# A change to a kernel

A Trainium2 kernel in raw Bass. Each change is traced through the code before it is run; then its result is given, and at the end why.

## The inputs

From the reference program:

~~~python
kernel_name = 'mk_gnn_resnorm_d4_gnn_r32_1c2ccd'
~~~

The reference program's inputs, by name, type and shape:

~~~text
x: float32 [50000, 64]
src: int32 [50000]
dst: int32 [50000]
edge_type_8: int32 [50000]
edge_weight1: float32 [50000, 1]
L1_gnn_W: float32 [8, 64, 64]
L2_gnn_eW1: float32 [129, 128]
L2_gnn_eb1: float32 [128]
L2_gnn_eW2: float32 [128, 128]
L2_gnn_eb2: float32 [128]
L2_gnn_nW1: float32 [192, 128]
L2_gnn_nb1: float32 [128]
L2_gnn_nW2: float32 [128, 64]
L2_gnn_nb2: float32 [64]
L3_gnn_W1: float32 [64, 64]
L3_gnn_b1: float32 [64]
L3_gnn_W2: float32 [64, 64]
L3_gnn_b2: float32 [64]
L3_gnn_W_emb: float32 [64, 64]
L3_gnn_b_emb: float32 [64]
~~~

## The kernel

This version passes the check below. Parts that the changes do not touch are left out, as marked.

~~~python
import itertools
import numpy as np
import concourse.bass as bass
from concourse import mybir
from contextlib import ExitStack
F32 = mybir.dt.float32
F16 = mybir.dt.float16
BF16 = mybir.dt.bfloat16
I32 = mybir.dt.int32
U16 = mybir.dt.uint16
ALU = mybir.AluOpType
ACT = mybir.ActivationFunctionType
AX = mybir.AxisListType
P = 128
N = 50000
D = 64
HID = 128
REL = 8
QUAD = 4
QUADS = 98
ROUNDS = QUADS // 2
QE = QUAD * P
FULLQ = N // QE
RESTQ = N - FULLQ * QE
T = QUADS * QUAD
NR = P * T
PADKEY = NR - 1
CH = 28
CHUNKS = T // CH
CROUNDS = CHUNKS // 2
CW = CH * D
# ... lines 32 to 37 left out
GS = 16
GROUPS = 49
STEPS = GS * GROUPS
BL = 8
BH = 49
BANKS = 49
RING = 4
SLOTS = 8
UNIT = 28
# ... lines 47 to 50 left out
HELD = 128
# ... lines 52 to 55 left out
XR = 8
ROWPARTS = 7
ROWS = T * D // ROWPARTS
EARLY = 5
LAG_STORE = 6
STORED = (7, 7, 7, 7, 7, 7, 4, 2, 1)
KS = STEPS // 7
# ... lines 63 to 70 stand in the diff
    return [slice(a, min(a + PIECE, count)) for a in range(0, count, PIECE)]
def flip128(nc, out, a, ident):
    return nc.tensor.matmul(out, a, ident, is_transpose=True, start=True, stop=True)
def clear(nc, sems):
# ... lines 75 to 79 left out
def rounds(eng, count, body, alone=1):
# ... lines 81 to 87 left out
def prepare(nc, K, src, dst, rel, ew, x, xp):
    with ExitStack() as ctx:
        def sb(name, shape, dt=F32):
            return ctx.enter_context(nc.sbuf_tensor(f"pre_{name}", shape, dt))
        sems = []
        def sem(name):
            sems.append(ctx.enter_context(nc.semaphore(f"pre_{name}")))
            return sems[-1]
# ... lines 96 to 107 left out
        s_weights = K["semaphore"]("weights")
# ... lines 109 to 117 left out
        def _(pool):
            nc.gpsimd.memset(K["ident"][:, :], 0.0).then_inc(s_const, 1)
# ... lines 120 to 216 left out
class Sorter:
    def __init__(self, nc, K, label, order, name, payload, listing):
        self.nc, self.K, self.label, self.order = nc, K, label, order
        self.listing, self.payload = listing, payload
        self.low, self.high = flat(K["low_" + name]), flat(K["high_" + name])
        self.s = {}
    def sem(self, name):
        if name not in self.s:
            self.s[name] = self.K["semaphore"](f"order_{name}")
        return self.s[name]
# ... lines 227 to 289 left out
    def hots(self, t0, count, hot_h, hot_l):
        nc, digit = self.nc, self.K["iotab"]
        part = slice(t0, t0 + count)
# ... lines 293 to 322 left out
        nc, K = self.nc, self.K
# ... lines 324 to 329 left out
        self.nc.tensor.matmul(self.p_s[0:BH, 0:1], self.K["after"][0:BH, 0:BH], self.row[:, :],
                              start=True, stop=True).then_inc(self.sem("base"), 1)
    def dve_starts(self, dve):
        nc, K = self.nc, self.K
# ... lines 334 to 352 left out
        nc, K = self.nc, self.K
# ... lines 354 to 371 left out
        nc, K = self.nc, self.K
# ... lines 373 to 386 left out
    def dve_table(self, dve):
        nc, K, order = self.nc, self.K, self.order
# ... lines 389 to 398 left out
        for half in range(2):
            dve.wait_ge(self.sem("pj"), half + 1)
            part = slice(half * T, (half + 1) * T)
# ... lines 402 to 436 left out
        self.step(dve, nc.vector.tensor_copy(order["table"][:, :], self.steps_i[:, :]))
        self.step(dve, nc.vector.tensor_scalar(order["table"][:, :], order["table"][:, :], HELD - 1, None,
                                               ALU.bitwise_and))
        self.step(dve, nc.vector.tensor_scalar(order["table"][:, :], order["table"][:, :], 6, None,
                                               ALU.logical_shift_left))
        self.step(dve, nc.vector.tensor_scalar(self.within[:, :], self.within[:, :], 22, None,
                                               ALU.logical_shift_left))
        nc.vector.tensor_tensor(order["table"][:, :], self.within[:, :], order["table"][:, :], ALU.bitwise_or
                                ).then_inc(self.sem("steps"), 1)
    def dve_payload(self, dve):
        nc, K, place = self.nc, self.K, self.place
# ... lines 448 to 474 left out
    def dve_unit(self, dve, u):
        nc = self.nc
        s_pos = self.sem("pos")
        part = slice(u * UNIT, (u + 1) * UNIT)
# ... lines 479 to 515 left out
    def pe_lookup(self, pe, q):
# ... lines 517 to 521 left out
        for j in range(QUAD):
            t = q * QUAD + j
            at = (t % UNIT) * 2 * BL
# ... lines 525 to 544 left out
def order_sources(nc, K, sort, x, y):
    with ExitStack() as ctx:
        def sb(name, shape, dt=F32):
            return ctx.enter_context(nc.sbuf_tensor(f"s_{name}", shape, dt))
        def ps(name, shape):
            return ctx.enter_context(nc.psum_tensor(f"s_{name}", shape, F32))
        def sem(name):
            return sort.sem(name)
        HC = CH // 2
# ... lines 554 to 558 left out
        NX = 4
# ... lines 560 to 572 left out
        rows = sb("rows", [9, HID])
        which = sb("which", [9, 3])
        centre = sb("centre", [P, REL])
        s_bias = sem("bias")
# ... lines 577 to 586 left out
        s_xout = [sem(f"xout{h}") for h in range(NX)]
        s_put = K["slots_dma"]
        before = K["landed"]()
# ... lines 590 to 618 left out
        def _(dve):
# ... lines 620 to 648 left out
            for q in range(QUADS):
# ... lines 650 to 658 left out
                if q >= 8 and q % 3 == 2 and scaled < HCHUNKS:
# ... lines 660 to 665 left out
                    scale = K["dis"][:, c * HC:(c + 1) * HC]
# ... lines 667 to 685 left out
            step(nc.vector.tensor_tensor(wemb[:, :], wemb[:, :], K["ident"][:, :], ALU.add))
# ... lines 687 to 693 left out
            step(nc.vector.tensor_reduce(which[:, :], K["ident"][0:9, 0:9].rearrange("p (b a) -> p b a", a=3), AX.X,
                                         ALU.add))
# ... lines 696 to 740 left out
def stair_pass(nc, label, K, order, column, source, sums, fresh=None, sort=None, extra=None, turned=None,
               start=None, scale=None, rows=None, normed=None, conv=None, finish=None):
    with ExitStack() as ctx:
        def sb(name, shape, dt=F32):
            return ctx.enter_context(nc.sbuf_tensor(f"{label}_{name}", shape, dt))
        def ps(name, shape):
            return ctx.enter_context(nc.psum_tensor(f"{label}_{name}", shape, F32))
        sems = []
        def sem(name):
            sems.append(ctx.enter_context(nc.semaphore(f"stair_{name}")))
            return sems[-1]
        msgs = sb("msgs", [P, HELD * D])
# ... lines 753 to 757 left out
        spare = [ps(f"spare{n}", [P, 512]) for n in range(3)]
        s_land = K["slots_dma"]
        before = K["landed"]()
# ... lines 761 to 767 left out
        s_group = sem("group")
# ... lines 769 to 788 left out
            s_list = sem("list")
            s_index = sem("index")
# ... lines 791 to 796 left out
        if rows is not None:
            s_begun = sem("begun")
            if start is not None:
                s_rows = [sem(f"rows{c}") for c in range(ROWPARTS)]
                begin = start.rearrange("(p t) f -> p (t f)", p=P)
        elif start is not None:
            first = [sb(f"first{r}", [P, 512]) for r in range(RING)]
            s_first = [sem(f"first{r}") for r in range(RING)]
            s_begun = sem("begun")
            begin = start.rearrange("(p t) f -> p (t f)", p=P)
        if turned is not None:
# ... lines 808 to 810 left out
            s_turned = sem("turned")
# ... lines 812 to 824 left out
        if conv is not None:
            weights, bias, y_out = conv
            y_to = y_out.rearrange("(p t) f -> p (t f)", p=P) if y_out is not None else None
            flat_x = [[msgs[:, (h * len(weights) + n) * 512:(h * len(weights) + n + 1) * 512]
                       for n in range(len(weights))] for h in range(2)]
            p_x = spare[1:1 + len(weights)] if finish is not None else [spare[1]]
            p_x2 = [p_x, [ring[:, 1024:1536], ring[:, 1536:2048]]] if finish is not None else [[spare[1]], [spare[2]]]
            p_o = [ring[:, h * 512:(h + 1) * 512] for h in range(2)]
# ... lines 833 to 835 left out
            s_value = sem("value")
            s_y = sem("y")
            s_yout = sem("yout")
        if finish is not None:
# ... lines 840 to 844 left out
            NC = 6
            sq = [msgs[:, base + h * 512:base + (h + 1) * 512] for h in range(2)]
            var = [sb(f"var{h}", [P, BL]) for h in range(2)]
            std = [sb(f"std{h}", [P, BL]) for h in range(2)]
            rstd = [sb(f"rstd{h}", [P, BL]) for h in range(NC)]
            s_xin = [sem(f"xin{n}") for n in range(XB)]
            s_odd = sem("odd")
            s_sq = sem("sq")
            s_var = sem("var")
            s_std = sem("std")
            s_rstd = sem("rstd")
        def bank(m, count=1):
            return rows[:, m * 512:(m + count) * 512]
        def of_nodes(ap):
            return ap.rearrange("p (t f) -> p t f", f=D)
        inner = ctx.enter_context(ExitStack())
# ... lines 861 to 890 stand in the diff
                pool.wait_ge(s_index, 1)
            for i in range(T):
                if i >= HELD and i % SLOTS == 0:
                    pool.wait_ge(s_room, (i - HELD) // SLOTS + 1)
                if i >= SLOTS:
                    pool.wait_ge(s_land[i % SLOTS], before + 16 * (i // SLOTS))
                pool.indirect_dma_start(
                    out=msgs[:, (i % HELD) * D:(i % HELD + 1) * D], out_offset=None, in_=source,
                    in_offset=bass.IndirectOffsetOnAxis(ap=order["index"][column][:, i:i + 1], axis=0)
                ).then_inc(s_land[i % SLOTS], 16)
            if finish is not None:
                for m in range(BANKS):
                    pool.wait_ge(s_rstd, m + 1)
# ... lines 904 to 914 stand in the diff
                sp.dma_start(entry[:, :, :].rearrange("p t c -> p (t c)"),
                             fresh.rearrange("(p t) c -> p (t c)", p=P)).then_inc(s_list, 16)
            if rows is not None and start is not None:
                for c in range(ROWPARTS):
                    if c == EARLY and fresh is not None:
                        sp.wait_ge(s_keys, 2)
                    sp.dma_start(rows[:, c * ROWS:(c + 1) * ROWS], begin[:, c * ROWS:(c + 1) * ROWS]
                                 ).then_inc(s_rows[c], 16)
# ... lines 923 to 925 left out
            for b in range(BATCHES):
                if HELD // SLOTS <= b + 1 < BATCHES:
                    used = sp.value_load(order["used"][0:1, b + 1 - HELD // SLOTS:b + 2 - HELD // SLOTS],
                                         min_val=1, max_val=GROUPS)
                    sp.wait_ge(s_group, used)
# ... lines 931 to 934 left out
                if turned is not None and b == 12:
                    sp.wait_ge(s_keyt, 2)
                    sp.dma_start(turned.rearrange("(k s) e -> s k e", k=7), keyt[:, :, :]).then_inc(s_turned, 16)
            if turned is not None:
                sp.wait_ge(s_turned, 16)
            if conv is not None:
                ends = list(itertools.accumulate(STORED))
                stores = 0
                def store(m, count):
                    sp.wait_ge(s_y, m + count)
                    if finish is None:
                        sp.dma_start(y_to[:, m * 512:(m + count) * 512], bank(m, count)).then_inc(s_yout, 16)
                        return 1
                    to_full = full[0:LASTP * T, :].rearrange("(p t) f -> p (t f)", p=LASTP)
                    part = slice(m * 512, (m + count) * 512)
                    sp.dma_start(to_full[0:112, part], bank(m, count)[0:112, :]).then_inc(s_yout, 16)
                    sp.dma_start(to_full[112:LASTP, part], bank(m, count)[112:LASTP, :]).then_inc(s_yout, 16)
                    last = min((m + count) * BL, LASTT) - m * BL
                    if last > 0:
                        sp.dma_start(full[LASTP * T + m * BL:LASTP * T + m * BL + last, :].rearrange(
                            "(a t) f -> a (t f)", a=1), bank(m, count)[LASTP:P, 0:last * D]).then_inc(s_yout, 16)
                        return 3
                    return 2
                for n in range(BANKS + LAG_STORE):
                    if finish is not None and n + XB < BANKS:
                        sp.wait_ge(s_pflip, n + 1)
                        sp.dma_start(x_held[n % XB][:, :], x_from[:, (n + XB) * 512:(n + XB + 1) * 512]
                                     ).then_inc(s_xin[n % XB], 16)
                    if n + 1 - LAG_STORE in ends:
# ... lines 964 to 980 stand in the diff
            nc.vector.tensor_copy(nodes[:, 0:P], K["iota"][:, 0:P]).then_inc(s_nodes, 1)
            if fresh is not None:
                nc.vector.tensor_tensor(tiles_of[:, :], K["iota"][0:PART, :], order["keys"][0:PART, :], ALU.subtract
# ... lines 984 to 993 left out
                for half in range(2):
                    dve.wait_ge(s_pkeys, half + 1)
                    part = slice(half * T, (half + 1) * T)
                    nc.vector.scalar_tensor_tensor(out=order["keys"][:, part], in0=order["keys"][:, part],
                                                   scalar=float(-P), in1=spare[1 + half][:, 0:T],
                                                   op0=ALU.mult, op1=ALU.add).then_inc(s_keys, 1)
                dve.wait_ge(s_keys, 2)
            dve.wait_ge(s_nodes, 1)
            for g in range(GROUPS):
                if g >= 2:
                    dve.wait_ge(s_group, g - 1)
# ... lines 1005 to 1045 left out
            if conv is not None:
                def variance_of(m):
                    dve.wait_ge(s_sq, m + 1)
                    nc.vector.tensor_reduce(var[m % 2][:, :], of_nodes(sq[m % 2]), AX.X, ALU.add).then_inc(s_var, 1)
                def inverse_of(m):
                    dve.wait_ge(s_std, m + 1)
                    if m >= NC:
                        dve.wait_ge(s_y, m - NC + 1)
                    nc.vector.reciprocal(rstd[m % NC][:, :], std[m % 2][:, :]).then_inc(s_rstd, 1)
                for m in range(BANKS):
                    h = m % 2
                    if finish is not None and h == 0 and m + 1 < BANKS:
                        dve.wait_ge(s_pflip, m + 2)
                        nc.vector.tensor_copy(flat_x[1][1], p_x2[1][1][:, :]).then_inc(s_odd, 1)
                    dve.wait_ge(s_prod, m + 1)
                    nc.vector.tensor_tensor(of_nodes(bank(m)), of_nodes(p_o[h]), bc(bias.unsqueeze(1), [P, BL, D]),
                                            ALU.add).then_inc(s_value, 1)
                    if finish is None:
                        dve.wait_ge(s_value, m + 1)
                        nc.vector.scalar_tensor_tensor(out=of_nodes(bank(m)), in0=of_nodes(bank(m)), scalar=0.0,
                                                       in1=bc(K["dinv"][:, m * BL:(m + 1) * BL].unsqueeze(2), [P, BL, D]),
                                                       op0=ALU.max, op1=ALU.mult).then_inc(s_y, 1)
# ... lines 1068 to 1070 left out
                    if m >= 2:
                        variance_of(m - 2)
                if finish is not None:
                    inverse_of(BANKS - 3)
# ... lines 1075 to 1087 stand in the diff
            for r in range(RING):
                mm = nc.tensor.matmul(ring[:, r * 512:(r + 1) * 512], blank[:, 0:P], blank[:, :], start=True, stop=True)
            if begins:
                mm.then_inc(s_begun, 1)
            if fresh is not None:
                pe.wait_ge(s_code, 1)
                for c in range(QUAD):
                    mm = flip128(nc, spare[0][0:PART, c * P:(c + 1) * P], code[:, c * PART:(c + 1) * PART],
                                 K["ident"][:, :])
# ... lines 1097 to 1110 left out
            for g in range(GROUPS):
                _, at = nc.values_load_multi_w_load_instructions(
# ... lines 1113 to 1125 left out
                mm.then_inc(s_group, 1)
# ... lines 1127 to 1139 left out
            if conv is not None:
# ... lines 1141 to 1154 left out
                def products(m):
# ... lines 1156 to 1158 left out
                    if m >= 2:
                        pe.wait_ge(s_value, m - 1)
                    for j in range(BL // 2):
                        for n, W in enumerate(weights):
                            mm = nc.tensor.matmul(p_o[m % 2][:, j * P:(j + 1) * P],
                                                  flat_x[m % 2][n][:, j * P:(j + 1) * P], W[:, :],
                                                  start=n == 0, stop=n == len(weights) - 1)
                    mm.then_inc(s_prod, 1)
                pe.wait_ge(s_stage, BL * BANKS)
                flips(0)
                for m in range(BANKS):
# ... lines 1170 to 1184 stand in the diff
                act.wait_ge(s_pcode, 1)
                nc.scalar.copy(codet[:, :, :], spare[0][0:PART, :].rearrange("p (c e) -> p c e", c=QUAD)
                               ).then_inc(s_codet, 1)
            def load_first(b):
                if rows is not None:
                    return
                act.dma_start(first[b % RING][:, :], begin[:, b * 512:(b + 1) * 512]).then_inc(s_first[b % RING], 16)
            def begin_bank(b):
                if rows is not None:
                    if start is not None:
                        act.wait_ge(s_rows[b * 512 // ROWS], 16)
# ... lines 1196 to 1198 left out
                act.wait_ge(s_first[b % RING], 16 * (b // RING + 1))
                nc.scalar.copy(ring[:, b % RING * 512:(b % RING + 1) * 512], first[b % RING][:, :]).then_inc(s_free, 1)
            def bank_out(m):
# ... lines 1202 to 1206 left out
                if scale is None:
                    nc.scalar.copy(held, ring[:, r * 512:(r + 1) * 512]).then_inc(s_stage, BL)
                    return
                for k in range(BL):
                    at = (r * BL + k) * D
                    nc.scalar.activation(held[:, k * D:(k + 1) * D], ring[:, at:at + D], ACT.Identity,
                                         scale=scale[:, m * BL + k:m * BL + k + 1]).then_inc(s_stage, 1)
# ... lines 1214 to 1233 left out
            for m in range(BANKS):
                r = m % RING
                done = act.value_load(order["banks"][0:1, m:m + 1], min_val=1, max_val=GROUPS)
                act.wait_ge(s_group, done)
# ... lines 1238 to 1241 left out
                if not begins:
                    nc.scalar.copy(ring[:, r * 512:(r + 1) * 512], blank[:, :]).then_inc(s_free, 1)
                elif m + RING < BANKS:
                    begin_bank(m + RING)
                if normed is not None:
                    if m >= 1:
                        act.wait_ge(s_sq, BL * m)
                    for k in range(BL):
# ... lines 1250 to 1255 stand in the diff
                if start is not None and m + 2 * RING < BANKS:
                    act.wait_ge(s_free, m + RING + 1)
                    load_first(m + 2 * RING)
            if rows is None:
                for r in range(RING):
                    act.wait_ge(s_store[r], 16 * ((BANKS - 1 - r) // RING + 1))
            if extra is not None:
                act.wait_ge(s_extra, 48)
            if conv is not None:
                def flat_out(m):
                    act.wait_ge(s_pflip, m + 1)
                    if m == 0:
                        act.wait_ge(s_group, GROUPS)
                    if m >= 2:
                        act.wait_ge(s_prod, m - 1)
                    for n in range(len(weights) - (m % 2 if finish is not None else 0)):
                        op = nc.scalar.copy(flat_x[m % 2][n], p_x2[m % 2][n][:, :])
                    op.then_inc(s_flat, 1)
                def deviation_of(m):
                    act.wait_ge(s_value, m + 1)
                    if m >= 2:
                        act.wait_ge(s_var, m - 1)
                    nc.scalar.activation(sq[m % 2], bank(m), ACT.Square).then_inc(s_sq, 1)
                def root_of(m):
                    act.wait_ge(s_var, m + 1)
                    if m >= 2:
                        act.wait_ge(s_rstd, m - 1)
                    nc.scalar.activation(std[m % 2][:, :], var[m % 2][:, :], ACT.Sqrt, scale=1.0 / D,
                                         bias=K["eps"][:, 0:1]).then_inc(s_std, 1)
                for m in range(BANKS):
                    flat_out(m)
# ... lines 1287 to 1289 left out
                            root_of(m - 3)
                if finish is not None:
                    root_of(BANKS - 4 + 1)
                    for m in (BANKS - 2, BANKS - 1):
# ... lines 1294 to 1308 stand in the diff
            sort.forget()
        clear(nc, sems)
def mlp_pass(nc, K, order, region, source, expanded, keyrows, ews, messages, sums, weights):
    with ExitStack() as ctx:
        def sb(name, shape, dt=F32):
            return ctx.enter_context(nc.sbuf_tensor(f"m_{name}", shape, dt))
        def ps(name, shape):
            return ctx.enter_context(nc.psum_tensor(f"m_{name}", shape, F32))
        sems = []
        def sem(name):
            sems.append(ctx.enter_context(nc.semaphore(f"mlp_{name}")))
            return sems[-1]
        pairs = region[:, 0:XR * 1024]
        msgs = region[:, XR * 1024:XR * 1024 + WHELD * HID]
# ... lines 1323 to 1329 left out
        e1 = [piece(2), piece(3)]
        biased = [piece(4), piece(5)]
        e2 = [piece(6), piece(7)]
        ew = [region.bitcast(BF16)[0:9, 2 * (later + n * QE):2 * (later + n * QE) + QE] for n in range(8, 12)]
        table = region.bitcast(I32)[0:1, later + 12 * QE:later + 12 * QE + STEPS]
# ... lines 1335 to 1341 left out
        before = K["landed"]()
# ... lines 1343 to 1350 left out
        s_turned = sem("turned")
# ... lines 1352 to 1358 left out
        s_e1 = sem("e1")
# ... lines 1360 to 1364 left out
        s_table = sem("table")
# ... lines 1366 to 1457 left out
        def _(dve):
            nc.vector.memset(blank[:, :], 0.0).then_inc(s_blank, 1)
            def turned(g):
# ... lines 1461 to 1483 left out
            nc.vector.tensor_scalar(table, order["table"][:, :], (WHELD - 1) << 6 | (RING * QUAD - 1) << 22, None,
                                    ALU.bitwise_and).then_inc(s_table, 1)
# ... lines 1486 to 1508 left out
        def _(pe):
# ... lines 1510 to 1513 left out
            for g in range(GROUPS):
# ... lines 1515 to 1519 left out
                at = pair[g % 2 * GS:g % 2 * GS + GS]
# ... lines 1521 to 1533 left out
            def turn(q):
# ... lines 1535 to 1537 left out
                at = q % (2 * XR) * QUAD * P
# ... lines 1539 to 1568 left out
            for g in range(GROUPS):
# ... lines 1570 to 1574 left out
                at = pair[g % 2 * GS:g % 2 * GS + GS]
# ... lines 1576 to 1591 left out
        def _(act):
# ... lines 1593 to 1612 left out
            def copy(q):
                act.wait_ge(s_pt, q + 1)
                if q >= 2:
                    act.wait_ge(s_p1, q - 1)
                nc.scalar.copy(ht[q % 2], p_t[:, :]).then_inc(s_ht, 1)
# ... lines 1618 to 1653 left out
def place_and_relate(nc, K, sort, x, agg, x1, xw, wall):
    with ExitStack() as ctx:
        def sb(name, shape, dt=F32):
            return ctx.enter_context(nc.sbuf_tensor(f"d_{name}", shape, dt))
        def ps(name, shape):
            return ctx.enter_context(nc.psum_tensor(f"d_{name}", shape, F32))
        sems = []
        def sem(name):
            sems.append(ctx.enter_context(nc.semaphore(f"relate_{name}")))
            return sems[-1]
# ... lines 1664 to 1668 left out
        value = sb("value", [P, CH, D])
# ... lines 1670 to 1673 left out
        var = sb("var", [P, CH])
        std = sb("std", [P, CH])
        rstd = sb("rstd", [P, CH])
# ... lines 1677 to 1691 left out
        s_value = sem("value")
        s_w = sem("w")
        s_c = sem("c")
        s_sq = sem("sq")
        s_var = sem("var")
        s_std = sem("std")
# ... lines 1698 to 1704 left out
        before = K["landed"]()
# ... lines 1706 to 1756 left out
        def _(dve):
# ... lines 1758 to 1762 left out
            def norm(c, n):
# ... lines 1764 to 1860 left out
        def _(act):
            def evacuate(w):
                if w >= 3:
                    act.wait_ge(s_store[w % 3], 16 * (w // 3))
                for k in range(by_dve, QUAD):
                    m = w * QUAD + k
                    act.wait_ge(s_pw, m + 1)
                    nc.scalar.copy(stage[w % 3][:, k, :], p_w[m % NW][:, :]).then_inc(s_ea, 1)
            for c in range(CHUNKS + 2):
                for n in range(UQ):
# ... lines 1871 to 1873 left out
                    if s >= 0:
# ... lines 1875 to 1877 left out
                        nc.scalar.copy(xt[s % 2][:, :, :], p_t[:, :, :]).then_inc(s_xt, 1)
                    if s >= 1:
                        evacuate(s - 1)
                    if 1 <= c <= CHUNKS and n == 4:
                        act.wait_ge(s_c, c)
                        nc.scalar.activation(sq[:, :, :], cent[:, :, :], ACT.Square).then_inc(s_sq, 1)
                    if 1 <= c <= CHUNKS and n == 5:
                        act.wait_ge(s_var, c)
                        nc.scalar.activation(std[:, :], var[:, :], ACT.Sqrt, scale=1.0 / D, bias=K["eps"][:, 0:1]
                                             ).then_inc(s_std, 1)
            evacuate(SLOTS_ALL - 1)
# ... lines 1889 to 1895 stand in the diff
        def sb(name, shape, dt=F32):
            return ctx.enter_context(nc.sbuf_tensor(f"n_{name}", shape, dt))
        def ps(name, shape):
            return ctx.enter_context(nc.psum_tensor(f"n_{name}", shape, F32))
        sems = []
        def sem(name):
# ... lines 1902 to 1908 stand in the diff
        result = [sb(f"result{h}", [P, CH, D]) for h in range(2)]
        scaled = [sb(f"scaled{h}", [P, CH, D]) for h in range(2)]
        sq = sb("sq", [P, CH, D])
        var = sb("var", [P, CH])
        std = sb("std", [P, CH])
        rstd = sb("rstd", [P, CH])
# ... lines 1915 to 1928 stand in the diff
        s_value = sem("value")
        s_sq = sem("sq")
        s_var = sem("var")
        s_std = sem("std")
        s_rstd = sem("rstd")
        s_x3 = sem("x3")
        s_y3 = sem("y3")
        inner = ctx.enter_context(ExitStack())
        block = inner.enter_context(nc.Block())
        def of_chunk(table, c, width):
            return table.rearrange("(p t) f -> p (t f)", p=P)[:, c * CH * width:(c + 1) * CH * width]
        @block.sync
        def _(sp):
            def load(c):
                h = c % 2
                if c >= 2:
                    sp.wait_ge(s_turn, NQ * (c - 1))
# ... lines 1946 to 1955 stand in the diff
                sp.wait_ge(s_x3, c + 1)
                sp.dma_start(of_chunk(x3, c, D), result[h][:, :, :].rearrange("p t f -> p (t f)")).then_inc(s_out[h], 16)
                sp.wait_ge(s_y3, c + 1)
                sp.dma_start(of_chunk(y3, c, D), scaled[h][:, :, :].rearrange("p t f -> p (t f)")).then_inc(s_out[h], 16)
# ... lines 1960 to 1970 left out
        def _(pe):
            def slot(j):
                return slice((j % 2 * 2 + j // 2) * P, (j % 2 * 2 + j // 2 + 1) * P)
            def turn(k):
# ... lines 1975 to 1980 stand in the diff
                    mm = flip128(nc, p_a[b][:, slot(j)], summed[c % 2][:, n * QUAD + j, :], K["ident"][:, :])
                mm.then_inc(s_turn, 1)
# ... lines 1983 to 2005 stand in the diff
                if k + 1 < QUADS:
                    turn(k + 1)
                first_product(k)
# ... lines 2009 to 2012 left out
        def _(act):
            def square(c):
                act.wait_ge(s_value, NQ * (c + 1))
                if c >= 1:
                    act.wait_ge(s_var, c)
                nc.scalar.activation(sq[:, :, :], value[c % 2][:, :, :], ACT.Square).then_inc(s_sq, 1)
            def root(c):
                act.wait_ge(s_var, c + 1)
                if c >= 1:
                    act.wait_ge(s_rstd, c)
                nc.scalar.activation(std[:, :], var[:, :], ACT.Sqrt, scale=1.0 / D, bias=K["eps"][:, 0:1]
                                     ).then_inc(s_std, 1)
            def flat_out(k):
                act.wait_ge(s_turn, k + 1)
                if k >= NB:
                    act.wait_ge(s_first, k - NB + 1)
                nc.scalar.copy(flat_a[k % NB][:, :], p_a[k % 2][:, :]).then_inc(s_flat, 1)
            flat_out(0)
            for k in range(QUADS):
# ... lines 2032 to 2034 left out
                act.wait_ge(s_first, k + 1)
                if k >= NB:
                    act.wait_ge(s_second, k - NB + 1)
                nc.scalar.activation(u[b][:, :], p_1[b][:, :], ACT.Silu, bias=weights["b1"][:, 0:1]).then_inc(s_u, 1)
                if k >= NQ and k % NQ == 2:
                    square(k // NQ - 1)
                if k >= NQ and k % NQ == 4:
                    root(k // NQ - 1)
            square(CHUNKS - 1)
# ... lines 2044 to 2059 stand in the diff
                nc.gpsimd.tensor_tensor(scaled[h][:, :, :], result[h][:, :, :],
                                        bc(K["dinv"][:, c * CH:(c + 1) * CH].unsqueeze(2), [P, CH, D]), ALU.mult
                                        ).then_inc(s_y3, 1)
        @block.vector
        def _(dve):
            def add(k):
                c, n, b = k // NQ, k % NQ, k % NB
                h = c % 2
                part = slice(n * QUAD, (n + 1) * QUAD)
                if n == 0:
                    dve.wait_ge(s_biased, c + 1)
                    if c >= 2:
# ... lines 2072 to 2078 stand in the diff
                nc.vector.tensor_reduce(var[:, :], sq[:, :, :], AX.X, ALU.add).then_inc(s_var, 1)
            def norm(c):
                h = c % 2
                dve.wait_ge(s_std, c + 1)
                nc.vector.reciprocal(rstd[:, :], std[:, :]).then_inc(s_rstd, 1)
                dve.wait_ge(s_rstd, c + 1)
                if c >= 2:
# ... lines 2086 to 2097 stand in the diff
        clear(nc, sems)
def gnn(nc, x, src, dst, rel, ew, W, eW1, eb1, eW2, eb2, nW1, nb1, nW2, nb2, W1, b1, W2, b2, We, be, out):
    def table(name, rows=NR, width=D):
        return nc.dram_tensor(name, [rows, width], F32, kind="Internal").ap()
    xp = table("x_padded")
# ... lines 2103 to 2109 stand in the diff
    xw = table("x_by_relation", NR * REL)
    listing = {n: nc.dram_tensor(f"list_{n}", [NR, 4], I32, kind="Internal").ap() for n in ("S", "D")}
    agg0 = table("agg0")
    sums2 = table("sums2", NR, HID)
    messages = table("messages", NR, HID)
    ews = nc.dram_tensor("ew_by_source", [T, 9, P], BF16, kind="Internal").ap()
    keyrows = nc.dram_tensor("keys_by_step", [STEPS, P], F16, kind="Internal").ap()
    x2s = table("pairs_by_edge", NR, 2 * D)
    with ExitStack() as ctx:
        def sb(name, shape, dt=F32):
            return ctx.enter_context(nc.sbuf_tensor(name, shape, dt))
        K = {name: sb(name, shape) for name, shape in (
            ("ident", [P, P]), ("before", [P, P]), ("after", [P, P]), ("iota", [P, STEPS]), ("slots", [P, QUAD]),
            ("bucket", [P, BL]), ("ones", [P, T]), ("eps", [P, 1]),
            ("dis", [P, T]), ("dinv", [P, T]), ("zero", [88, 2 * D]))}
# ... lines 2125 to 2130 left out
        K["slots_dma"] = [semaphore(f"slot{r}") for r in range(SLOTS)]
# ... lines 2132 to 2140 left out
        orders = {n: {"index": {c: sb(f"index_{n}{c}", [P, T], I32) for c in columns},
                      "used": sb(f"used_{n}", [1, 64], U16), "keys": sb(f"keys_{n}", [P, STEPS]),
                      "table": sb(f"table_{n}", [1, STEPS], I32), "gates": sb(f"gates_{n}", [1, GROUPS, 2], U16), "banks": sb(f"banks_{n}", [1, 64], U16)}
                  for n, columns in (("S", (0, 2)), ("D", (0, 2)))}
        orders["S"]["halves"] = sb("halves", [1, 2 * GROUPS, 2], U16)
        orders["S"]["half_banks"] = sb("half_banks", [1, BANKS, 2], U16)
        orders["S"]["expand"] = sb("expand", [1, STEPS], I32)
# ... lines 2148 to 2190 left out
        for order in orders.values():
            order["prior16"] = prior16
        prepare(nc, K, src, dst, rel, ew, x, xp)
        sorts = {n: Sorter(nc, K, n.lower(), orders[n], key, payload, listing[n])
                 for n, key, payload in (("S", "src", ("dst", "src", "ew")), ("D", "dst", ("src", "rel", None)))}
        order_sources(nc, K, sorts["S"], xp, y0)
        stair_pass(nc, "e0", K, orders["S"], 0, y0, agg0, scale=K["dis"], fresh=listing["S"], sort=sorts["D"], extra=ews, turned=keyrows)
        place_and_relate(nc, K, sorts["D"], xp, agg0, x1, xw, wall)
# ... lines 2199 to 2209 stand in the diff
        stair_pass(nc, "e3", K, orders["D"], 0, y3, None, start=y3, scale=K["dinv"], rows=rows,
                   conv=([w1], spread["1"][:, :], y4))
        stair_pass(nc, "e4", K, orders["D"], 0, y4, None, scale=K["dinv"], rows=rows,
                   conv=([w2, wemb], spread["2"][:, :], None), finish=(x3, out))
# ... lines 2214 to 2233 left out
~~~

## The check

Each version is built for the chip and then run in the instruction-level simulator with its race detector on. The run must end, and the outputs must be finite and agree with the reference within bounds. A version can fail by a data race, a semaphore race, a deadlock, NaN or inf, wrong values, a read of memory that it has not written, or a refusal by the build. The simulator fills memory that was never written with NaN and refuses most reads of bytes that still belong to an earlier tile.

## Change 1, to the kernel above

~~~diff
--- before.py
+++ after.py
@@ -63,8 +63,7 @@
 WHELD = 64
 WSLOTS = WHELD // SLOTS
 PIECE = 4
-TBANKS = 4
-TBUFS = 4
+NORMED = (7, 7, 7, 7, 7, 7, 4, 2, 1)
 def bc(ap, shape):
     return ap.to_broadcast(shape)
 def pieces(count):
@@ -861,30 +860,16 @@
         block = inner.enter_context(nc.Block())
         to = sums.rearrange("(p t) f -> p (t f)", p=P) if rows is None else None
         if normed is not None:
-            x_out, x_turned = (table.rearrange("(p t) f -> p (t f)", p=P) for table in normed)
+            x_out = normed.rearrange("(p t) f -> p (t f)", p=P)
             var = sb("var", [P, T])
-            std = sb("std", [P, T])
+            log = sb("log", [P, T])
             rstd = sb("rstd", [P, T])
             s_sq = sem("sq")
-            s_std = sem("std")
+            s_log = sem("log")
             s_rstd = sem("rstd")
-            s_norm_pool = sem("norm_pool")
-            s_norm_dve = sem("norm_dve")
-            s_pturn = sem("pturn")
-            s_turn = sem("turn")
+            s_norm = sem("norm")
             s_xout = sem("xout")
-            s_tout = [sem(f"tout{h}") for h in range(TBUFS)]
-            def by_pool(m):
-                return m % 5 in (0, 2)
-            def wait_normed(eng, count):
-                eng.wait_ge(s_norm_pool, sum(by_pool(m) for m in range(count)))
-                if count > 1:
-                    eng.wait_ge(s_norm_dve, sum(not by_pool(m) for m in range(count)))
-            def normalize(on, m):
-                return on.tensor_tensor(of_nodes(bank(m)), of_nodes(bank(m)),
-                                        bc(rstd[:, m * BL:(m + 1) * BL].unsqueeze(2), [P, BL, D]), ALU.mult)
-            def flat_t(m, count=1):
-                return msgs[:, m % (TBUFS * TBANKS) * 512:(m % (TBUFS * TBANKS) + count) * 512]
+            normed_at = list(itertools.accumulate(NORMED))
         @block.gpsimd
         def _(pool):
             if fresh is not None:
@@ -904,11 +889,6 @@
                     nc.gpsimd.tensor_tensor(of_nodes(bank(m)), of_nodes(bank(m)),
                                             bc(rstd[m % NC][:, :].unsqueeze(2), [P, BL, D]), ALU.mult
                                             ).then_inc(s_y, 1)
-            if normed is not None:
-                pool.wait_ge(s_rstd, 1)
-                for m in range(BANKS):
-                    if by_pool(m):
-                        normalize(nc.gpsimd, m).then_inc(s_norm_pool, 1)
         @block.sync
         def _(sp):
             if fresh is not None:
@@ -964,17 +944,6 @@
                         k = ends.index(n + 1 - LAG_STORE)
                         stores += store(ends[k] - STORED[k], STORED[k])
                 sp.wait_ge(s_yout, 16 * stores)
-            if normed is not None:
-                starts = range(0, BANKS, TBANKS)
-                for n, m in enumerate(starts):
-                    count = min(TBANKS, BANKS - m)
-                    wait_normed(sp, m + count)
-                    sp.dma_start(x_out[:, m * 512:(m + count) * 512], bank(m, count)).then_inc(s_xout, 16)
-                    sp.wait_ge(s_turn, m + count)
-                    sp.dma_start(x_turned[:, m * 512:(m + count) * 512], flat_t(m, count)).then_inc(s_tout[n % TBUFS], 16)
-                sp.wait_ge(s_xout, 16 * len(starts))
-                for h in range(TBUFS):
-                    sp.wait_ge(s_tout[h], 16 * len(starts[h::TBUFS]))
         @block.vector
         def _(dve):
             nc.vector.memset(blank[:, :], 0.0).then_inc(s_blank, 1)
@@ -1075,13 +1044,6 @@
                     for m in (BANKS - 2, BANKS - 1):
                         variance_of(m)
                         inverse_of(m)
-            if normed is not None:
-                dve.wait_ge(s_std, 1)
-                nc.vector.reciprocal(rstd[:, :], std[:, :]).then_inc(s_rstd, 1)
-                dve.wait_ge(s_rstd, 1)
-                for m in range(BANKS):
-                    if not by_pool(m):
-                        normalize(nc.vector, m).then_inc(s_norm_dve, 1)
         @block.tensor
         def _(pe):
             pe.wait_ge(s_blank, 1)
@@ -1170,15 +1132,6 @@
                     if m + 1 < BANKS:
                         flips(m + 1)
                     products(m)
-            if normed is not None:
-                for m in range(BANKS):
-                    wait_normed(pe, m + 1)
-                    if m >= len(spare):
-                        pe.wait_ge(s_turn, m - len(spare) + 1)
-                    for j in range(BL // 2):
-                        mm = flip128(nc, spare[m % len(spare)][:, j * P:(j + 1) * P], bank(m)[:, j * P:(j + 1) * P],
-                                     K["ident"][:, :])
-                    mm.then_inc(s_pturn, 1)
         @block.scalar
         def _(act):
             if fresh is not None:
@@ -1250,6 +1203,22 @@
                         t = m * BL + k
                         nc.scalar.activation(blank[:, k * D:(k + 1) * D], rows[:, t * D:(t + 1) * D], ACT.Square,
                                              accum_out=var[:, t:t + 1]).then_inc(s_sq, 1)
+                    if m + 1 in normed_at:
+                        n = normed_at.index(m + 1)
+                        first_bank = m + 1 - NORMED[n]
+                        part = slice(first_bank * BL, (m + 1) * BL)
+                        act.wait_ge(s_sq, BL * (m + 1))
+                        nc.scalar.activation(log[:, part], var[:, part], ACT.Ln, scale=1.0 / D, bias=K["eps"][:, 0:1]
+                                             ).then_inc(s_log, 1)
+                        act.wait_ge(s_log, n + 1)
+                        nc.scalar.activation(rstd[:, part], log[:, part], ACT.Exp, scale=-0.5).then_inc(s_rstd, 1)
+                        act.wait_ge(s_rstd, n + 1)
+                        for t in range(part.start, part.stop):
+                            nc.scalar.activation(rows[:, t * D:(t + 1) * D], rows[:, t * D:(t + 1) * D], ACT.Identity,
+                                                 scale=rstd[:, t:t + 1]).then_inc(s_norm, 1)
+                        act.wait_ge(s_norm, part.stop)
+                        act.dma_start(x_out[:, first_bank * 512:(m + 1) * 512], bank(first_bank, NORMED[n])
+                                      ).then_inc(s_xout, 16)
                 if rows is not None:
                     continue
                 act.dma_start(to[:, m * 512:(m + 1) * 512], stage[r][:, :]).then_inc(s_store[r], 16)
@@ -1294,15 +1263,7 @@
                         deviation_of(m)
                         root_of(m)
             if normed is not None:
-                act.wait_ge(s_sq, T)
-                nc.scalar.activation(std[:, :], var[:, :], ACT.Sqrt, scale=1.0 / D, bias=K["eps"][:, 0:1]
-                                     ).then_inc(s_std, 1)
-                act.wait_ge(s_group, GROUPS)
-                for m in range(BANKS):
-                    act.wait_ge(s_pturn, m + 1)
-                    if m % TBANKS == 0 and m >= TBUFS * TBANKS:
-                        act.wait_ge(s_tout[m // TBANKS % TBUFS], 16 * (m // TBANKS // TBUFS))
-                    nc.scalar.copy(flat_t(m), spare[m % len(spare)][:, :]).then_inc(s_turn, 1)
+                act.wait_ge(s_xout, 16 * len(NORMED))
         inner.close()
         if sort is not None:
             sems += list(sort.s.values())
@@ -1889,7 +1850,7 @@
         inner.close()
         clear(nc, sems + list(sort.s.values()))
         sort.forget()
-def node_pass(nc, K, x2, x2t, sums, x3, y3, weights):
+def node_pass(nc, K, x2, sums, x3, y3, weights):
     NQ = CH // QUAD
     NB = 3
     with ExitStack() as ctx:
@@ -1902,7 +1863,8 @@
             sems.append(ctx.enter_context(nc.semaphore(f"node_{name}")))
             return sems[-1]
         rows = [sb(f"rows{h}", [P, CH, D]) for h in range(2)]
-        turned = [sb(f"turned{h}", [P, CW]) for h in range(2)]
+        biased = [sb(f"biased{h}", [P, CH, D]) for h in range(2)]
+        flat_x = [sb(f"flat_x{b}", [P, QE // 2]) for b in range(NB)]
         summed = [sb(f"summed{h}", [P, CH, HID]) for h in range(2)]
         flat_a = [sb(f"flat_a{b}", [HID, QE]) for b in range(NB)]
         value = [sb(f"value{h}", [P, CH, D]) for h in range(2)]
@@ -1915,14 +1877,15 @@
         u = [sb(f"u{b}", [HID, QE]) for b in range(NB)]
         p_a = [ps(f"p_a{b}", [HID, QE]) for b in range(2)]
         p_1 = [ps(f"p_1{b}", [HID, QE]) for b in range(NB)]
-        p_o = [ps(f"p_o{b}", [P, 2 * QUAD, D]) for b in range(NB)]
+        p_o = [ps(f"p_o{b}", [P, 2 * QUAD, D]) for b in range(2)]
+        p_x = ps("p_x", [P, 2, QE // 2])
         s_rows = [sem(f"rows{h}") for h in range(2)]
-        s_turned = [sem(f"turned{h}") for h in range(2)]
         s_summed = [sem(f"summed{h}") for h in range(2)]
         s_out = [sem(f"out{h}") for h in range(2)]
         s_biased = sem("biased")
         s_turn = sem("turn")
         s_flat = sem("flat")
+        s_flat_x = sem("flat_x")
         s_first = sem("first")
         s_u = sem("u")
         s_second = sem("second")
@@ -1946,10 +1909,7 @@
                 sp.dma_start(summed[h][:, :, :].rearrange("p t f -> p (t f)"), of_chunk(sums, c, HID)
                              ).then_inc(s_summed[h], 16)
                 if c >= 2:
-                    sp.wait_ge(s_first, NQ * (c - 1))
-                sp.dma_start(turned[h][:, :], of_chunk(x2t, c, D)).then_inc(s_turned[h], 16)
-                if c >= 2:
-                    sp.wait_ge(s_value, NQ * (c - 1))
+                    sp.wait_ge(s_biased, c - 1)
                 sp.dma_start(rows[h][:, :, :].rearrange("p t f -> p (t f)"), of_chunk(x2, c, D)).then_inc(s_rows[h], 16)
             def store(c):
                 h = c % 2
@@ -1975,6 +1935,13 @@
                 c, n, b = k // NQ, k % NQ, k % 2
                 if n == 0:
                     pe.wait_ge(s_summed[c % 2], 16 * (c // 2 + 1))
+                    pe.wait_ge(s_rows[c % 2], 16 * (c // 2 + 1))
+                if k >= 2:
+                    pe.wait_ge(s_flat_x, k - 1)
+                for j in range(2):
+                    at = n * QUAD + 2 * j
+                    nc.tensor.matmul(p_x[:, b, j * P:(j + 1) * P], rows[c % 2][:, at:at + 2, :].rearrange("p t f -> p (t f)"),
+                                     K["ident"][:, :], is_transpose=True, start=True, stop=True)
                 if k >= 2:
                     pe.wait_ge(s_flat, k - 1)
                 for j in range(QUAD):
@@ -1983,23 +1950,22 @@
             def first_product(k):
                 c, n, b = k // NQ, k % NQ, k % NB
                 h = c % 2
-                if n == 0:
-                    pe.wait_ge(s_turned[h], 16 * (c // 2 + 1))
                 pe.wait_ge(s_flat, k + 1)
                 if k >= NB:
                     pe.wait_ge(s_u, k - NB + 1)
                 nc.tensor.matmul(p_1[b][:, :], weights["Wa"][:, :], flat_a[b][:, :], start=True, stop=False)
+                pe.wait_ge(s_flat_x, k + 1)
                 for e in range(2):
                     mm = nc.tensor.matmul(p_1[b][:, e * 2 * P:(e + 1) * 2 * P], weights["Wx"][:, e, :],
-                                          turned[h][:, n * QUAD * D:(n + 1) * QUAD * D], start=False, stop=e == 1)
+                                          flat_x[b][:, :], start=False, stop=e == 1)
                 mm.then_inc(s_first, 1)
             def second_product(k):
                 b = k % NB
                 pe.wait_ge(s_u, k + 1)
-                if k >= NB:
-                    pe.wait_ge(s_value, k - NB + 1)
+                if k >= 2:
+                    pe.wait_ge(s_value, k - 1)
                 for j in range(QUAD):
-                    mm = nc.tensor.matmul(p_o[b][:, j, :], u[b][:, slot(j)], weights["W"][:, :], start=True, stop=True)
+                    mm = nc.tensor.matmul(p_o[k % 2][:, j, :], u[b][:, slot(j)], weights["W"][:, :], start=True, stop=True)
                 mm.then_inc(s_second, 1)
             turn(0)
             for k in range(QUADS):
@@ -2044,16 +2010,19 @@
             root(CHUNKS - 1)
         @block.gpsimd
         def _(pool):
-            def biased(c):
+            def bias_rows(c):
                 h = c % 2
                 pool.wait_ge(s_rows[h], 16 * (c // 2 + 1))
-                nc.gpsimd.tensor_tensor(rows[h][:, :, :], rows[h][:, :, :],
+                if c >= 2:
+                    pool.wait_ge(s_value, NQ * (c - 1))
+                    pool.wait_ge(s_turn, NQ * (c - 1))
+                nc.gpsimd.tensor_tensor(biased[h][:, :, :], rows[h][:, :, :],
                                         bc(weights["b"].unsqueeze(1), [P, CH, D]), ALU.add).then_inc(s_biased, 1)
-            biased(0)
+            bias_rows(0)
             for c in range(CHUNKS):
                 h = c % 2
                 if c + 1 < CHUNKS:
-                    biased(c + 1)
+                    bias_rows(c + 1)
                 pool.wait_ge(s_x3, c + 1)
                 if c >= 2:
                     pool.wait_ge(s_out[h], 32 * (c // 2))
@@ -2072,7 +2041,7 @@
                         dve.wait_ge(s_x3, c - 1)
                         dve.wait_ge(s_sq, c - 1)
                 dve.wait_ge(s_second, k + 1)
-                nc.vector.tensor_tensor(value[h][:, part, :], p_o[b][:, 0:QUAD, :], rows[h][:, part, :], ALU.add
+                nc.vector.tensor_tensor(value[h][:, part, :], p_o[k % 2][:, 0:QUAD, :], biased[h][:, part, :], ALU.add
                                         ).then_inc(s_value, 1)
             def variance(c):
                 dve.wait_ge(s_sq, c + 1)
@@ -2086,12 +2055,22 @@
                     dve.wait_ge(s_out[h], 32 * (c // 2))
                 nc.vector.tensor_tensor(result[h][:, :, :], value[h][:, :, :],
                                         bc(rstd[:, :].unsqueeze(2), [P, CH, D]), ALU.mult).then_inc(s_x3, 1)
+            def flat_out(k):
+                dve.wait_ge(s_turn, k + 1)
+                if k >= NB:
+                    dve.wait_ge(s_first, k - NB + 1)
+                nc.vector.tensor_copy(flat_x[k % NB][:, :], p_x[:, k % 2, :]).then_inc(s_flat_x, 1)
+            flat_out(0)
             for k in range(QUADS):
-                add(k)
+                if k + 1 < QUADS:
+                    flat_out(k + 1)
+                if k >= 1:
+                    add(k - 1)
                 if k >= NQ and k % NQ == 3:
                     variance(k // NQ - 1)
                 if k >= NQ and k % NQ == 5:
                     norm(k // NQ - 1)
+            add(QUADS - 1)
             variance(CHUNKS - 1)
             norm(CHUNKS - 1)
         inner.close()
@@ -2103,7 +2082,6 @@
     y0 = table("y0")
     x1 = table("x1")
     x2 = table("x2")
-    x2t = table("x2_turned")
     x3 = table("x3")
     y3 = table("y3")
     y4 = table("y4")
@@ -2199,11 +2177,11 @@
         sorting.close()
         holding = ctx.enter_context(ExitStack())
         rows = holding.enter_context(nc.sbuf_tensor("rows", [P, T * D], F32))[:, :]
-        stair_pass(nc, "e1", K, orders["D"], 2, xw, None, fresh=listing["D"], start=x1, rows=rows, normed=(x2, x2t))
+        stair_pass(nc, "e1", K, orders["D"], 2, xw, None, fresh=listing["D"], start=x1, rows=rows, normed=x2)
         mlp_pass(nc, K, orders["S"], rows, x2, x2s, keyrows, ews, messages, sums2,
                  weights={"W1": we1, "w1d": we1d16, "W2": we2, "b1": be1, "b2": be2})
         holding.close()
-        node_pass(nc, K, x2, x2t, sums2, x3, y3,
+        node_pass(nc, K, x2, sums2, x3, y3,
                   weights={"Wx": wnx, "Wa": wna, "b1": bn1, "W": wn2, "b": spread["n2"][:, :]})
         holding = ctx.enter_context(ExitStack())
         rows = holding.enter_context(nc.sbuf_tensor("rows_late", [P, T * D], F32))[:, :]
~~~

### Trace

**Step 1. The diff, in order.**
- `TBANKS`/`TBUFS` give way to `NORMED`.
- `stair_pass` drops the turned table and its semaphores. It adds `log`, `s_log`, `s_norm` and `normed_at`.
- The Pool, SP, Vector and PE normalising loops go. ACT gets Ln, Exp, in-place scaling of `rows` and a DMA per group, and the tail waits on `s_xout`.
- `node_pass` loses `turned` and gains `biased[2]` and `flat_x[3]`. `p_o` falls from 3 to 2, and `p_x` of [P, 2, 256] is new.
- The SP load guards change. `turn` flips x into `p_x`, and `first_product` reads `flat_x`.
- `second_product` and `add` use `k % 2`. Pool writes `biased`, and Vector gets `flat_out`.
- `gnn` drops `x2t`.

**Step 2. Do the groups cover the banks?** 7·6+4+2+1 = 49. The accumulated ends are 7, 14, 21, 28, 35, 42, 46, 48, 49. At m=6, n=0, `first_bank`=0 and part is 0:56. At m=27, n=3, `first_bank`=21 and part is 168:224. At m=48, n=8, `first_bank`=48 and part is 384:392. All 392 columns are covered once.

**Step 3. Is the ACT chain ordered?** The squares of bank m increment `s_sq` by BL. `act.wait_ge(s_sq, BL * (m + 1))` is 56 at m=6 and 392 at the end, so `var[:, part]` is complete. Ln then Exp are separated by `s_log >= n + 1`, and scaling by `s_rstd >= n + 1`. `s_norm` reaches `part.stop` before the DMA. exp(-0.5·ln(var/64+eps)) is the inverse root, with a positive argument as long as eps is positive. The table errors the Trainium skill gives for exp are hundreds of ULP, which is small. These waits close same-engine hazards.

**Step 4. Can in-place scaling hurt a later starter?** At m=6 the scaled banks are 0–6, while `begin_bank(m + RING)` has reached bank 10 and reads only `rows` of banks not yet evacuated. The scaled banks are already begun and evacuated. The squares read unscaled values, since their count is awaited first. No overlap remains.

**Step 5. Do the removed waits leave anything loose?** The old `act.wait_ge(s_group, GROUPS)` protected `msgs` from `flat_t` writes, and those writes are gone. `spare` is no longer written at the tail. The output DMAs share `s_xout`, but the only wait is for 144, the full sum of nine DMAs, so no partial count can satisfy it. The region's reuse by `mlp_pass` comes after that wait.

**Step 6. Layout of `flat_x`.** A transpose of `rows[..., at:at+2, :]` puts (parity, feature) on 128 partitions and nodes in columns. Two of these fill 256 columns. The old table's slice `n * QUAD * D` had 256 columns of the same pair flips, so `Wx` still matches. The operands are fp32 in and out, and the matmul output of 256 columns fits in the bank.

**Step 7. Space.** `biased` is 2·28·64·4 = 14336 bytes, which equals the removed `turned` (2·1792·4). `flat_x` adds 3·1024 bytes. Growth is 3 KiB, and the large `rows` tensor is closed at that point. PSUM is `p_a` 2 + `p_1` 3 + `p_o` 2 + `p_x` 1 = 8 banks, exactly full. `p_x` is 2·256·4 = 2048 bytes, so both of its halves lie in one bank.

**Step 8. Buffer reuse in SBUF.** Load c=2 overwrites `rows[0]`. It waits for `s_turn >= 7`, the last flip of chunk 0, after which the in-order PE has finished the x flips, and for `s_biased >= 1`, Pool's read of chunk 0. `biased[0]` for c=2 waits for `s_value >= 7`, all adds of chunk 0. `flat_x[0]` at k=3 waits for `s_first >= 1`, and MATMULs finish in order. `p_o[0]` at k=2 waits for `s_value >= 1`, which is add(0). All of these are guarded.

**Step 9. Progress.** Vector goes flat_out(0), flat_out(1), flat_out(2), add(0). flat_out(2) needs `s_turn >= 3`. PE's turn(2) needs `s_flat_x >= 1` and `s_flat >= 1`, both available early. first_product(0) needs `s_flat_x >= 1`. In the middle, flat_out(k+1) needs turn(k+1) and first_product(k-2). The second_product call site in lines 2009–2012 is left out. With a lag of one product its `s_value >= k - 1` wait is met by an earlier Vector trip. No cycle shows in the printed lines. SP's load order is partly unseen.

**Step 10. Can PE write the `p_x` bank while Vector reads it?** PE at turn(k) waits:
`if k >= 2: pe.wait_ge(s_flat_x, k - 1)`
and then writes `p_x[:, k % 2, ...]`. Vector waits `dve.wait_ge(s_turn, k + 1)` and reads `p_x[:, k % 2, :]`.
- k=1: there is no `s_flat_x` wait at all. PE issues turn(0), then turn(1) directly. Vector's flat_out(0) becomes ready as soon as turn(0) ends, so it reads half 0 while turn(1) writes half 1.
- k=2: the wait is for `s_flat_x >= 1`, meaning flat_out(0). flat_out(1), reading half 1, may still run while turn(2) writes half 0.
- Middle, k=50: the wait is for 49 increments, meaning through flat_out(48). flat_out(49) reads half 1 while half 0 is written.
- Last, k=97: the wait is for 96 increments, through flat_out(95). flat_out(96) is unordered with turn(97).

Does another wait order them? Before turn(k), PE ran first_product(k-2), which waits `s_flat_x >= k - 1`, the same value. `s_flat >= k - 1` is about ACT's copies. `s_u` and `s_value` trail further. At k=1 there is no product in between to wait on anything. Nothing orders flat_out(k-1) with turn(k)'s x flips.

The bytes are disjoint, so this is no overwrite. But the Trainium skill's PSUM page says a TensorE write and a VectorE read in one bank × quadrant at once raise `PSUM_COLLISION`, even on disjoint columns, and that guarding must be by bank and not by address. Both accesses span all 128 partitions, hence all four quadrants. Each half is safe by address alone, and the bank is not.

**Step 11. Are the neighbours free of the same fault?** `p_a[b]` is [128, 512], a whole bank per b, and `p_o` is padded to 2·QUAD·D = 512 columns, also a whole bank. ACT on `p_a[k % 2]` and PE on the other are therefore in different banks. Only `p_x` folds two alternating buffers into one bank. Its `start=True` clears only written bits, and nothing accumulates there, so values do not suffer from that.

**Step 12. Weighing.** The stair changes, layouts, SBUF reuse and progress close on the printed lines. The one open finding is the unordered PE write and Vector read of the single `p_x` bank, present from turn(1) against flat_out(0) and repeated every trip. Short flips could miss a read in one timing. A check of ordering, or 98 trips of close pipelining, should expose it. The forecast is a PSUM bank conflict in `node_pass`.

Verdict before the run: it fails with a data race (chance of passing: 12 in 100).

### Result

The version failed with a data race.

~~~text
PsumBankConflict: PSUM bank conflict (core 0): DVE READ(n_p_x) and the earlier PE WRITE(n_p_x) both use PSUM bank 7, partitions 0-31, and nothing orders them: the earlier instruction is PE instruction #8759 and engine DVE is only synchronized with PE instructions through #8757.
Prior Instruction I-88089 :  PE Matmult out=[dt.float32@n_p_x_set+384:[[512, 128], [1, 128]]] in=[dt.float32@ident_set:[[128, 128], [1, 128]], dt.float32@n_rows0_set+384:[[1792, 128], [1, 128]]] start_tensor_calc=True stop_tensor_calc=True is_transpose=True tile_size=(128, 128) tile_position=(0, 0) 
Current Instruction I-90822 : DVE TensorCopy wait:S[node_turn]>=1 out=[dt.float32@n_flat_x0_set:[[256, 128], [1, 256]]] in=[dt.float32@n_p_x_set:[[512, 128], [1, 256]]]  update:S[node_flat_x]++1
  Fil
~~~

## Trying a fix

Step 10 already found this. PE #8759 writes `n_p_x` at offset 384, which is the second x flip of `turn(1)`. DVE's `flat_out(0)` waits only `S[node_turn]>=1`, which covers PE through #8757. PSUM is full, so ordering the shared bank is the cure.

~~~diff
--- before.py
+++ after.py
@@ -1937,6 +1937,6 @@
                     pe.wait_ge(s_summed[c % 2], 16 * (c // 2 + 1))
                     pe.wait_ge(s_rows[c % 2], 16 * (c // 2 + 1))
-                if k >= 2:
-                    pe.wait_ge(s_flat_x, k - 1)
+                if k >= 1:
+                    pe.wait_ge(s_flat_x, k)
                 for j in range(2):
                     at = n * QUAD + 2 * j
~~~

Now `turn(k)` writes `p_x` only after `flat_out(k - 1)`, and `flat_out(k)` follows `turn(k)` through `s_turn`, so the bank always has one user. The new wait could close a cycle. However, `flat_out(k - 1)` stands behind `add(k - 3)` at most, and needs products that PE likely issued before `turn(k)`, going by the left-out lines. PSUM stays at eight banks. A fault further on in the node pass or later could still show. Chance of passing: 88 in 100.

The patched version passed the check.

The run confirms that the added wait cures the fault, and the progress argument holds in simulation; the patched version was not run on a chip. The patch gives up the overlap of `turn(k)` with `flat_out(k - 1)`, so the two halves of `p_x` no longer serve as a double buffer. "stands behind `add(k - 3)` at most" is off by one: `flat_out(k - 1)` comes before `add(k - 3)`, and the last `add` before it is `add(k - 4)`, which on some trips is followed by a `variance` or a `norm`.

## Why change 1 failed

The deciding rule is on the Trainium skill's PSUM page: PE and Vector must be kept apart by bank × quadrant, and colliding reads mostly return wrong data. A chip would be harmed whenever the two overlap in time (not run). Before the change, `node_pass` loaded the turned x by DMA into SBUF, and the flips in `stair_pass` cycled through `spare`, whose tiles of [P, 512] fill a bank each.

The trace in hindsight. The forecast was right, and step 10 decided it. Its counts hold on recounting: 49 increments at k=50, 96 at k=97, and `first_product(k-2)` waiting for `k - 1`. Step 7's eight full banks also hold. Step 4 leans on left-out lines of `bank_out` and `begin_bank`, and step 9 on the unseen call of `second_product`. The patched version keeps the `stair_pass` changes and the eight banks and passes, so those doubts are settled for the simulator. Step 12's remark that short flips could miss a read in one timing is not tested, because the message reports missing order and not an overlap in time.

To carry over. When a change double-buffers a PSUM tile that PE writes and Vector reads, check whether both halves share a 2 KiB bank in the same 32-partition quadrants. If they do, each write must wait for the newest read of that bank in those quadrants, not only for the last read of its own half.
